# A change to a kernel

A Trainium2 kernel in Tile. Each change is traced through the code before it is run; then its result is given, and at the end why.

## The inputs

From the reference program:

~~~python
kernel_name = 'mk_adaln_attn_ffn_d1_seqx_r4_553b1d'
~~~

The reference program's inputs, by name, type and shape:

~~~text
x: float32 [8, 512, 256]
cond_1024: float32 [8, 256]
L0_cond_Wx: float32 [256, 256]
L0_cond_Wh: float32 [256, 256]
L0_cond_b: float32 [256]
L0_attn_A_log: float32 [64]
L0_attn_D: float32 [256]
L0_attn_C_re: float32 [256, 64]
L0_attn_C_im: float32 [256, 64]
L0_attn_log_dt: float32 [256]
L0_cond2_W_f: float32 [256, 256]
L0_cond2_b_f: float32 [256]
L0_cond2_W_i: float32 [256, 256]
L0_cond2_b_i: float32 [256]
L0_cond2_W_h: float32 [256, 256]
L0_cond2_b_h: float32 [256]
L0_ffn_router_w: float32 [256, 16]
L0_ffn_router_b: float32 [16]
L0_ffn_w_gate: float32 [16, 256, 352]
L0_ffn_w_up: float32 [16, 256, 352]
L0_ffn_w_down: float32 [16, 352, 256]
L0_ffn_sw_gate: float32 [256, 352]
L0_ffn_sw_up: float32 [256, 352]
L0_ffn_sw_down: float32 [352, 256]
~~~

## The kernel

This version passes the check below. Parts that the changes do not touch are left out, as marked.

~~~python
import numpy as np
from contextlib import ExitStack
import concourse.bass as bass
import concourse.tile as tile
from concourse import mybir
from concourse.masks import make_identity
F32 = mybir.dt.float32
F32R = mybir.dt.float32r
F16 = mybir.dt.float16
I32 = mybir.dt.int32
U32 = mybir.dt.uint32
AF = mybir.ActivationFunctionType
ALU = mybir.AluOpType
AX = mybir.AxisListType
PSUM = bass.MemoryType.PSUM
DRAM = bass.MemoryType.DRAM
B, T, D = 8, 512, 256
C, L, W, NCHEAP = 16, 32, 40, 20
NS = 64
CL = 64
GP = 16
NG = 128 // GP
E, F, CAP = 16, 352, 640
CARRY_TOL = 2e-6
WARM = 16
def body(tc, A, out, dbg=None):
    nc = tc.nc
    dbg = dbg or {}
    with ExitStack() as es:
        const = es.enter_context(tc.tile_pool(name="const", bufs=1))
        dram = es.enter_context(tc.tile_pool(name="dram", bufs=1, space=DRAM))
        ident = const.tile([128, 128], F32, name="ident")
        make_identity(nc, ident)
        idh = const.tile([128, 128], F16, name="idh")
        nc.vector.tensor_copy(idh, ident)
        h0T = const.tile([128, 2, B], F32, name="h0T")
        slab = es.enter_context(tc.tile_pool(name="slab", bufs=1))
# ... lines 38 to 41 left out
        if "x1" in dbg:
            nc.sync.dma_start(dbg["x1"].rearrange("(k p) b t -> p k b t", p=128), x1)
            return
        stage_ffn(tc, A, es, ident, h0T, x1, slab, dram, out, dbg)
def carry_differs(nc, pool, pt, ident, s0, end):
    df = pool.tile([128, 2, 120], F32, tag="df", name="df", bufs=1)
    nc.vector.tensor_tensor(df, s0[:, :, 8:128], end[:, :, 0:120], ALU.subtract)
    mx = pool.tile([128, 1], F32, tag="mx", name="mx", bufs=1)
    nc.vector.tensor_reduce(mx, df.rearrange("p k n -> p (k n)"), AX.X, ALU.max, apply_absolute_value=True)
    p = pt.tile([128, 512], F32, tag="pt", name="p")
    nc.tensor.transpose(p[0:1, 0:128], mx, ident)
    m1 = pool.tile([1, 1], F32, tag="m1", name="m1", bufs=1)
    nc.vector.tensor_reduce(m1, p[0:1, 0:128], AX.X, ALU.max)
    flag = pool.tile([1, 1], I32, tag="flag", name="flag", bufs=1)
    nc.vector.tensor_scalar(flag, m1, CARRY_TOL, None, ALU.is_gt)
    return flag
def stage_rnn_conv(tc, A, es, ident, idh, h0T, slab, dram, dbg):
    nc = tc.nc
    xp = es.enter_context(tc.tile_pool(name="xp", bufs=1))
    x32 = xp.tile([128, 2, L, 128], F32, name="x32")
    tabs = es.enter_context(tc.tile_pool(name="tabs", bufs=1))
    tw = es.enter_context(tc.tile_pool(name="tw", bufs=1))
    cst = es.enter_context(tc.tile_pool(name="cst", bufs=1))
    pt = es.enter_context(tc.tile_pool(name="pt", bufs=1, space=PSUM))
    NB = 3
    tab = [tabs.tile([128, 6, 2, GP * NS], F16, name=f"tab{i}") for i in range(NB)]
    xw = slab.tile([128, L, 2, 2, 128], F16, tag="A", name="xw")
    H = slab.tile([128, 2, T, 2, B], F16, tag="B", name="H")
    NA = W - L
    order = list(range(L - NA, L)) + list(range(0, L - NA))
    S = 256.0
    with ExitStack() as r:
        wk = r.enter_context(tc.tile_pool(name="wk", bufs=2))
        wp = r.enter_context(tc.tile_pool(name="wp", bufs=1))
        pr = r.enter_context(tc.tile_pool(name="pr", bufs=2, space=PSUM))
        pw = r.enter_context(tc.tile_pool(name="pw", bufs=3, space=PSUM))
# ... lines 78 to 82 left out
        wz = tw.tile([128, 256], F16, tag="t2", name="wz")
        nc.vector.memset(wz, 0.0)
        pz = pt.tile([128, 512], F32, tag="pt", name="pz")
        for _ in range(WARM):
            nc.tensor.matmul(pz[:, 0:256], wz[:, 0:128], wz, start=True, stop=True)
        def weight(nm, q, tag):
            w = tw.tile([128, 2, 256], F32, tag=tag, name="w")
            q.dma_start(w, A[nm].rearrange("(k p) n -> p k n", p=128))
            hi = wp.tile([128, 2, 256], F16, name="hi" + nm)
            lo = wp.tile([128, 2, 256], F16, name="lo" + nm)
            nc.vector.tensor_scalar(hi, w, S, None, ALU.mult)
            nc.vector.scalar_tensor_tensor(lo, w, S, hi, ALU.mult, ALU.subtract)
            return hi, lo
        wxh, wxl = weight("L0_cond_Wx", nc.scalar, "t1")
        bias = wp.tile([128, 2], F32, name="bias")
# ... lines 98 to 100 left out
        s0 = wp.tile([128, 2, 128], F32, name="s0")
        end = wp.tile([128, 2, 128], F32, name="end")
        def xprep():
            for g in range(L // 4):
                t0 = order[g * 4]
                xh = wk.tile([128, 2, 512], F16, tag="xh", name="xh")
                xl = wk.tile([128, 2, 512], F16, tag="xl", name="xl")
                for k in range(2):
                    xf = x32[:, k, t0:t0 + 4, :].rearrange("p t n -> p (t n)")
                    nc.vector.tensor_copy(xh[:, k, :], xf)
                    nc.vector.tensor_tensor(xl[:, k, :], xf, xh[:, k, :], ALU.subtract)
                yield
                for m in range(2):
                    p = pw.tile([128, 512], F32, tag="pw", name="pw")
                    seq = [(w, x, k) for (w, x) in ((wxh, xh), (wxl, xh), (wxh, xl)) for k in range(2)]
                    for n, (w, x, k) in enumerate(seq):
                        nc.tensor.matmul(p, w[:, k, m * 128:(m + 1) * 128], x[:, k, :], start=(n == 0), stop=(n == 5))
                    pv = p.rearrange("p (t n) -> p t n", t=4)
                    hi, lo = xw[:, t0:t0 + 4, 0, m, :], xw[:, t0:t0 + 4, 1, m, :]
                    nc.scalar.activation(hi, pv, AF.Identity, bias=bias[:, m:m + 1])
                    nc.vector.scalar_tensor_tensor(lo, pv, bias[:, m:m + 1], hi, ALU.add, ALU.subtract)
                    yield
        def state(full):
            st = []
            for z in range(2):
                hs = wk.tile([128, 2, 2, 64], F16, tag=f"hs{z}", name="hs")
                st.append((hs[:, 0], hs[:, 1], wk.tile([128, 2, 64], F32, tag=f"hf{z}", name="hf", bufs=1) if full else None))
            return st
        def state_H(t):
            st = []
            for z in range(2):
                hl = []
                for q in range(2):
                    o = H[:, q, L - 1 - t, :, :]
                    hl.append(bass.AP(tensor=o.tensor, offset=o.offset + (C - 1 - z * 8) * L * 16,
                                      ap=[list(o.ap[0]), [8, 2], [-16 * L, 8], [1, 8]]))
                st.append((hl[0], hl[1], wk.tile([128, 2, 64], F32, tag=f"hf{z}", name="hf", bufs=1)))
            return st
        pmm = InOrder(tc, nc.tensor.matmul)
        def lanes(v, lo):
            return v[:, :, lo:64] if len(v.shape) == 3 else v
        def step(tau, coff, hin, cheap, dst, keep=None):
            for z in range(2):
                lo, n = max(coff - z * 64, 0), 64 - max(coff - z * 64, 0)
                x0 = z * 64 + lo - coff
                ps = pr.tile([128, 2, 64], F32, tag=f"pr{z}", name="ps")
                seq = [(m, idh, xw[:, tau, q, m, x0:x0 + n]) for q in range(1 if cheap else 2) for m in range(2)]
                if hin is not None:
                    for w, q in [(whh, 0)] if cheap else [(whh, 0), (whl, 0), (whh, 1)]:
                        seq += [(m, w[:, k, m * 128:(m + 1) * 128], lanes(hin[z][q], lo)[:, k]) for k in range(2) for m in range(2)]
                for c, (m, w, v) in enumerate(seq):
                    pmm(ps[:, m, lo:64], w, v, start=(c == 0), stop=(c >= len(seq) - 2), skip_group_check=True)
                hi, low, hf = dst[z]
                like = lambda v: v.rearrange("p k (c b) -> p k c b", b=B) if len(hi.shape) == 4 else v
                nc.scalar.activation(lanes(hi, lo), like(ps[:, :, lo:64]), AF.Tanh, scale=1 / S)
                if hf is not None:
                    hv = keep[:, :, z * 64 + lo:z * 64 + 64] if keep is not None else hf[:, :, lo:64]
                    nc.scalar.activation(hv, ps[:, :, lo:64], AF.Tanh, scale=1 / S)
                    nc.vector.tensor_tensor(lanes(low, lo), like(hv), lanes(hi, lo), ALU.subtract)
        def main_phase(side=None):
            st = state(False)
            for z in range(2):
                src = s0[:, :, z * 64:(z + 1) * 64]
                nc.vector.tensor_copy(st[z][0], src)
                nc.vector.tensor_tensor(st[z][1], src, st[z][0], ALU.subtract)
            for t in range(L):
                nx = state_H(t)
                step(t, 0, st, False, nx, end if t == L - 1 else None)
                st = nx
                if side is not None:
                    side(t)
        prep = xprep()
        for _ in range(3):
            next(prep)
        tables = None
        steps = [(L - NA + w, 16) for w in range(NA)] + [(w, 8) for w in range(L)]
        st = None
        for n, (tau, coff) in enumerate(steps):
            next(prep, None)
            if n == 0:
                whh, whl = weight("L0_cond_Wh", nc.scalar, "t2")
            if n == 4:
                tables = s4d_tables(tc, A, cst, pt, ident, tab, dram)
                table_values, place = tables[0:2]
            if n > 4 and n % 10 == 5 and n // 10 < NB:
                hl = table_values(n // 10, tw, True)
                if n > 10:
                    nc.gpsimd.memset(tab[n // 10].rearrange("p a h n -> p (a h n)").bitcast(F32), 0.0)
                place(n // 10, hl, tab[n // 10])
            nx = state(n + 1 >= NCHEAP)
            if n == NA - 1:
                nc.vector.tensor_copy(nx[0][0][:, :, 8:16], h0T)
            step(tau, coff, st, n < NCHEAP, nx, s0 if n == len(steps) - 1 else None)
            st = nx
        nc.vector.tensor_copy(s0[:, :, 0:8], h0T)
        table_values, place, dec, mask = tables
        hl3 = []
        main_phase(lambda t: hl3.append(table_values(3, tw, True)) if t == 2 else None)
        flag = carry_differs(nc, wk, pt, ident, s0, end)
        fv = nc.values_load(flag[0:1, 0:1], min_val=0, max_val=1)
        with tc.If(fv > 0):
# ... lines 202 to 204 left out
    if "u" in dbg:
        uo = dbg["u"]
        for hl in range(2):
            for k in range(2):
                nc.sync.dma_start(uo[hl, k * 128:(k + 1) * 128], H[:, hl, :, k])
        return None
    U = slab.tile([128, 128, 2, 64], F16, tag="A", name="U")
    with ExitStack() as r:
        pu = r.enter_context(tc.tile_pool(name="pu", bufs=4, space=PSUM))
        n = 0
        for b in range(B):
            for hl in range(2):
                pp = pu.tile([128, 8, 128], F16, tag="pu", name="pp")
# ... lines 218 to 221 left out
                if n % 2 == 0:
                    nc.scalar.copy(U[:, :, hl, b * 8:(b + 1) * 8], src)
                else:
                    nc.vector.tensor_copy(U[:, :, hl, b * 8:(b + 1) * 8], src)
                n += 1
    Y = U.rearrange("p q l n -> p q (l n)").bitcast(F32)
    with ExitStack() as r:
        pg = r.enter_context(tc.tile_pool(name="pg", bufs=2, space=PSUM))
        py = r.enter_context(tc.tile_pool(name="py", bufs=2, space=PSUM))
        cw = r.enter_context(tc.tile_pool(name="cw", bufs=2))
        tw2 = r.enter_context(tc.tile_pool(name="tw2", bufs=1))
        t3 = slab.tile([128, 6, 2, GP * NS], F16, tag="B", name="t3")
        tab = tab + [t3]
        NB += 1
        fl = lambda t: t.rearrange("p q b c -> p (q b c)")
        nc.vector.memset(t3[:, 0:3], 0.0)
        nc.gpsimd.memset(t3[:, 3:6], 0.0)
        place(3, hl3[0], t3)
        vals = {4: table_values(4, tw2, False), 5: table_values(5, tw, False)}
        for g in range(NG * 2):
# ... lines 242 to 245 left out
            G = pg.tile([128, 8, 64], F32, tag="pg", name="G")
            Yp = py.tile([128, 8, 8, 8], F32, tag="py", name="Yp")
# ... lines 248 to 250 left out
            dm = cw.tile([128, 8, 8, 8], F32, tag="dm", name="dm")
            nc.gpsimd.tensor_tensor(dm, dec[:, g * 8:g * 8 + 8].unsqueeze(2).unsqueeze(3).broadcast_to([128, 8, 8, 8]),
                                    mask.unsqueeze(1).unsqueeze(1).broadcast_to([128, 8, 8, 8]), ALU.mult)
            S_ = cw.tile([128, 8, 8, 8], F32, tag="S", name="S")
            nc.vector.tensor_tensor_scan(fl(S_), fl(dm), G.rearrange("p q n -> p (q n)"), 0.0, ALU.mult, ALU.add)
            R = cw.tile([128, 2, 8, 8, 7], F16, tag="R", name="R")
            Sv = S_.rearrange("p q b c -> p (q b) c")[:, :, 0:7]
            Rv = R.rearrange("p l q b c -> p l (q b) c")
            nc.scalar.copy(Rv[:, 0], Sv)
            nc.vector.tensor_tensor(Rv[:, 1], Sv, Rv[:, 0], ALU.subtract)
            for q in range(8):
                yv = Yp[:, q].rearrange("p b c -> p (b c)")
                for n, (a, l) in enumerate(((0, 0), (1, 0), (0, 1))):
                    nc.tensor.matmul(yv, tv[:, a, q], U[:, g * 8 + q, l, :], start=(q == 0 and n == 0), stop=False, skip_group_check=True)
            for q in range(8):
                for n, (a, l) in enumerate(((0, 0), (1, 0), (0, 1))):
                    nc.tensor.matmul(Yp[:, q, :, 1:8], qv[:, a, q], R[:, l, q], start=False, stop=(n == 2), skip_group_check=True)
            nc.scalar.copy(Y[:, g * 8:(g + 1) * 8, :], Yp.rearrange("p q b c -> p q (b c)"))
            if z == 1 and gg + NB < NG:
                place(gg + NB, vals.pop(gg + NB), tb)
                if gg + NB + 2 < NG:
                    vals[gg + NB + 2] = table_values(gg + NB + 2, tw if gg % 2 else tw2, False)
        x1 = slab.tile([128, 2, B, T], F32, tag="B", name="x1")
        px = r.enter_context(tc.tile_pool(name="px", bufs=3, space=PSUM))
        xv = x32.rearrange("p k t (c r b) -> p k b c r t", r=2, b=B)
        for b in range(B):
            for c4 in range(2):
                p = px.tile([128, 4, 2, 64], F32, tag="px", name="p")
                for j in range(4):
                    nc.tensor.transpose(p[:, j].rearrange("p h t -> p (h t)"), Y[:, :, b * 8 + c4 * 4 + j], ident)
                for k in range(2):
                    nc.vector.tensor_tensor(
                        x1[:, k, b, c4 * 256:(c4 + 1) * 256].rearrange("p (c r t) -> p c r t", c=4, r=2),
                        p[:, :, k, :].rearrange("p c (r t) -> p c r t", r=2),
                        xv[:, k, b, c4 * 4:c4 * 4 + 4], ALU.add)
    return x1
def s4d_tables(tc, A, cst, pt, ident, tab, dram):
    nc = tc.nc
    dtp = cst.tile([128, 128], F32, name="dtp")
    dtrow = cst.tile([128, 128], F32, name="dtrow")
    arow = cst.tile([128, NS], F32, name="arow")
    acol = cst.tile([128, 1], F32, name="acol")
    ct = cst.tile([128, 128], F32, name="ct")
    dcol = cst.tile([128, 2], F32, name="dcol")
# ... lines 295 to 306 left out
    dec = cst.tile([128, 128], F32, name="dec")
    nc.scalar.activation(dec, dta, AF.Exp, scale=-float(CL))
    tcol = cst.tile([128, NS], F32, name="tcol")
    nc.gpsimd.iota(tcol, [[1, NS]], base=1, channel_multiplier=0, allow_small_or_imprecise_dtypes=True)
    ri = cst.tile([128, 1], I32, name="ri")
    nc.gpsimd.iota(ri, [[0, 1]], base=0, channel_multiplier=1)
    nc.vector.tensor_scalar(ri, ri, 1, None, ALU.arith_shift_right)
    scol = cst.tile([128, 1], F32, name="scol")
    nc.vector.tensor_copy(scol, ri)
    nc.vector.tensor_scalar(scol, scol, -1.0, None, ALU.mult)
    ones2 = cst.tile([128, 2], F16, name="ones2")
# ... lines 318 to 320 left out
    mask = cst.tile([128, 8], F32, name="mask")
    nc.vector.memset(mask, 1.0)
    nc.vector.memset(mask[:, 0:1], 0.0)
    clear = lambda t: t.rearrange("p a h n -> p (a h n)").bitcast(F32)
    nc.gpsimd.memset(clear(tab[0]), 0.0)
    k0 = cst.tile([128, 2], F32, name="k0")
    one2 = cst.tile([128, 2], F32, name="one2")
    nc.vector.tensor_copy(one2, ones2)
    p = pt.tile([128, 512], F32, tag="pt", name="p")
    nc.tensor.matmul(p[:, 0:2], ct, one2, start=True, stop=True)
    nc.vector.tensor_tensor(k0, p[:, 0:2], dcol, ALU.add)
    k0hl = cst.tile([128, 2, 2], F16, name="k0hl")
    nc.vector.tensor_copy(k0hl[:, 0, :], k0)
    nc.vector.tensor_tensor(k0hl[:, 1, :], k0, k0hl[:, 0, :], ALU.subtract)
    KR = 2 * CL + 1
    kd = dram.tile([NG, 2, 2, KR, GP], F16, name="kd")
# ... lines 337 to 340 left out
    def table_values(g, tw, early):
        f2 = lambda v: v.rearrange("p a b -> p (a b)")
        sub = nc.gpsimd.tensor_tensor if early else nc.vector.tensor_tensor
        cp = nc.vector.tensor_copy if early else nc.scalar.copy
        hl = tw.tile([128, 4, GP * NS], F16, tag="hl", name="hl")
        h4 = hl.rearrange("p a (n q) -> p a n q", q=GP)
        for z in range(2):
            ps = slice(g * GP + z * 8, g * GP + z * 8 + 8)
            bp = lambda v: v[:, ps].unsqueeze(1).broadcast_to([128, NS, 8])
            bn = lambda v: v.unsqueeze(2).broadcast_to([128, NS, 8])
            ph, pl, qh, ql = (h4[:, a, :, z * 8:z * 8 + 8] for a in range(4))
            t2 = tw.tile([128, NS, 8], F32, tag="t2", name="t2")
# ... lines 353 to 355 left out
            cp(qh, t2)
            sub(ql, t2, qh, ALU.subtract)
        pk = pt.tile([128, GP, 2], F32, tag="pt", name="pk")
        qv = hl.rearrange("p a (t q) -> p a q t", q=GP)
# ... lines 360 to 362 left out
        kh = tw.tile([CL, 2, 2, GP], F16, tag="kh", name="kh")
        pkv = pk[0:CL].rearrange("p q h -> p h q")
        nc.vector.tensor_copy(kh[:, :, 0, :], pkv)
        nc.vector.tensor_tensor(kh[:, :, 1, :], pkv, kh[:, :, 0, :], ALU.subtract)
        nc.sync.dma_start(kd[g, :, :, CL + 1:KR, :].rearrange("h l t q -> t (h l) q"), kh.rearrange("p h l q -> p (h l) q"))
        for z in range(2):
            ps = slice(g * GP + z * 8, g * GP + z * 8 + 8)
            ph, pl = (h4[:, a, :, z * 8:z * 8 + 8] for a in range(2))
            t1 = tw.tile([128, NS, 8], F32, tag="t1", name="t1")
# ... lines 372 to 374 left out
            cp(ph, t1)
            sub(pl, t1, ph, ALU.subtract)
        return hl
    def place(g, hl, dst):
        for h in range(2):
            nc.sync.dma_start(dst[h::2, 0:2, h, :], hl[h::2, 0:2])
            nc.sync.dma_start(dst[h * 64:(h + 1) * 64, 2:4, h, :], hl[h * 64:(h + 1) * 64, 2:4])
            sl = kd[g, h, 0].rearrange("t q -> (t q)")[0:CL * GP]
            ap = bass.AP(tensor=sl.tensor, offset=sl.offset + GP, ap=[[GP, 64], [KR * GP, 2], [1, CL * GP]])
            nc.sync.dma_start(dst[h::2, 4:6, h, :], ap)
    return table_values, place, dec, mask
class InOrder:
    def __init__(self, tc, fn, last=None):
        self.tc, self.fn, self.last = tc, fn, last if last is not None else []
    @classmethod
    def joined(cls, other, fn):
        return cls(other.tc, fn, other.last)
    def __call__(self, *args, **kw):
        ins = self.fn(*args, **kw)
        if self.last:
            self.tc.add_manual_dep(ins.ins, self.last.pop().ins.name, mybir.DependencyInfo(mybir.DependencyClass.NoSync, mybir.DependencyReason.DATA),
                                   reason="table sets of ScalarE in turn")
        self.last.append(ins)
        return ins
def split_r(copy, tt, hi, lo, src):
    copy(hi, src)
    tt(lo, src, hi.bitcast(F32), ALU.subtract)
def stage_mlp(nc, fg, wg, wu, wd):
    r = [fg.tile([128, 2, F], F32, tag=tag, name="r") for tag in "fg"] + [fg.tile([128, 3, 256], F32, tag="f", name="r")]
    for t, w in zip(r, (wg, wu)):
        nc.sync.dma_start(t, w.rearrange("(k p) f -> p k f", p=128))
    nc.sync.dma_start(r[2][:, 0:2, :], wd[0:256, :].rearrange("(k p) d -> p k d", p=128))
    nc.sync.dma_start(r[2][0:96, 2, :], wd[256:352, :])
    return r
def weight_tiles(wsp):
    return ([wsp.tile([128, 2, 2, F], F32R, tag=t, name=t) for t in ("gh", "gl")]
            + [wsp.tile([128, 3, 256], F32R, tag=t, name=t) for t in ("dh", "dl")])
def split_mlp(r, W, copy, tt):
    gh, gl, dh, dl = W
    for gu in range(2):
        for k in range(2):
            split_r(copy, tt, gh[:, k, gu], gl[:, k, gu], r[gu][:, k])
            yield
    for n, k in ((128, slice(0, 2)), (96, slice(2, 3))):
        split_r(copy, tt, dh[:n, k], dl[:n, k], r[2][:n, k])
        yield
def prep_mlp(nc, fg, wsp, wg, wu, wd):
    W = weight_tiles(wsp)
    for _ in split_mlp(stage_mlp(nc, fg, wg, wu, wd), W, nc.scalar.copy, nc.vector.tensor_tensor):
        pass
    return W
FCH = ((0, 128), (128, 128), (256, 96))
def gate_up(nc, pgu, wk, W, xh, xl, n, acth, actl, o0, q, tags, side=None):
    gh, gl = W[0], W[1]
    for j, (f0, fw) in enumerate(FCH):
        pq = []
        for gu in range(2):
            p = pgu.tile([128, 512], F32, tag=tags[gu], name="p")
            c = 0
            for k in range(2):
                for (w, x) in ((gh, xh), (gl, xh), (gh, xl)):
                    q.mm(p[:fw, :n], w[:, k, gu, f0:f0 + fw], x[:, k, :], start=(c == 0), stop=(c == 5))
                    c += 1
            pq.append(p)
        sg = wk.tile([128, 512], F32, tag="sg", name="sg")
        q.act(sg[:fw, :n], pq[0][:fw, :n], AF.Silu)
        ac = sg
        q.tt(ac[:fw, :n], sg[:fw, :n], pq[1][:fw, :n], ALU.mult)
        q.copy(acth[:fw, j, o0:o0 + n], ac[:fw, :n])
        q.tt(actl[:fw, j, o0:o0 + n], ac[:fw, :n], acth[:fw, j, o0:o0 + n].bitcast(F32), ALU.subtract)
        if side:
            side(j)
class Free:
    def __init__(self, nc, act=None):
        self.mm, self.tp = nc.tensor.matmul, nc.tensor.transpose
        self.act, self.copy, self.tt = act or nc.scalar.activation, nc.scalar.copy, nc.vector.tensor_tensor
class Queues:
    def __init__(self, tc):
        nc = tc.nc
        self.mm = InOrder(tc, nc.tensor.matmul)
        self.tp = InOrder.joined(self.mm, nc.tensor.transpose)
        self.act = InOrder(tc, nc.scalar.activation)
        self.copy = InOrder.joined(self.act, nc.scalar.copy)
        self.tt = InOrder(tc, nc.vector.tensor_tensor)
        self.pool = InOrder(tc, nc.gpsimd.indirect_dma_start)
def down(mm, p, W, acth, actl, o0, stop):
    dh, dl = W[2], W[3]
    c = 0
    for j, (f0, fw) in enumerate(FCH):
        for (a, w) in ((acth, dh), (acth, dl), (actl, dh)):
            mm(p, a[:fw, j, o0:o0 + 128], w[:fw, j, :], start=(c == 0), stop=(stop and c == 8))
            c += 1
NT = B * T // 128
TRASH = B * T
def stage_ffn(tc, A, es, ident, h0T, x1, slab, dram, out, dbg):
    nc = tc.nc
    wsp = es.enter_context(tc.tile_pool(name="wsp", bufs=1))
    fg = es.enter_context(tc.tile_pool(name="fg", bufs=4))
    cs = es.enter_context(tc.tile_pool(name="cs2", bufs=1))
    hidT = slab.tile([128, 2, B, T], F32, tag="A", name="hidT")
    hidd = dram.tile([TRASH + 128, D], F32, name="hidd")
    rw = cs.tile([128, 2, E], F32, name="rw")
    nc.sync.dma_start(rw, A["L0_ffn_router_w"].rearrange("(k p) e -> p k e", p=128))
    rb = cs.tile([128, E], F32, name="rb")
    nc.gpsimd.dma_start(rb, A["L0_ffn_router_b"].partition_broadcast(128))
    ioh = cs.tile([128, 128], F16, name="ioh")
    nc.gpsimd.iota(ioh, [[1, 128]], base=0, channel_multiplier=0, allow_small_or_imprecise_dtypes=True)
    ioe = cs.tile([128, E], F32, name="ioe")
    nc.gpsimd.iota(ioe, [[1, E]], base=0, channel_multiplier=0, allow_small_or_imprecise_dtypes=True)
    pcol = cs.tile([128, 1], F32, name="pcol")
    nc.gpsimd.iota(pcol, [[0, 1]], base=0, channel_multiplier=1, allow_small_or_imprecise_dtypes=True)
    tri = cs.tile([128, 128], F16, name="tri")
    nc.vector.tensor_scalar(tri, ioh, pcol, None, ALU.is_gt)
    ones = cs.tile([128, 128], F16, name="ones")
    nc.vector.memset(ones, 1.0)
    p2048 = cs.tile([128, 1], F32, name="p2048")
    nc.vector.tensor_scalar(p2048, pcol, 2048.0, None, ALU.add)
    tokv = cs.tile([128, NT], F32, name="tokv")
    nc.gpsimd.iota(tokv[:, 0:NT // 2], [[128, NT // 2]], base=-2048, channel_multiplier=1, allow_small_or_imprecise_dtypes=True)
    nc.gpsimd.iota(tokv[:, NT // 2:NT], [[128, NT // 2]], base=1, channel_multiplier=1, allow_small_or_imprecise_dtypes=True)
    one32 = cs.tile([128, 1], F32, name="one32")
    nc.vector.memset(one32, 1.0)
    one32 = one32.broadcast_to([128, T])
    acc = cs.tile([128, E], F16, name="acc")
    nc.vector.memset(acc, 0.0)
    with tc.tile_pool(name="zp", bufs=1) as zp:
        zrow = zp.tile([128, D], F32, name="zrow")
# ... lines 502 to 504 left out
    idx = cs.tile([128, E * CAP // 128], I32, name="idx")
    wsl = cs.tile([128, E * CAP // 128], F32, name="wsl")
    arms = cs.tile([1, E], I32, name="arms")
    with ExitStack() as s2:
        W0 = _gates_and_shared(tc, A, s2, ident, h0T, x1, hidT, hidd, out, cs, fg, wsp,
                          (rw, rb, ioh, ioe, p2048, tri, ones, tokv, one32, acc, idx, wsl, arms), dbg)
    if "hidT" in dbg:
        nc.sync.dma_start(dbg["hidT"].rearrange("(k p) b t -> p k b t", p=128), hidT)
        return
    _experts(tc, A, ident, hidd, out, fg, wsp, slab, W0, idx, wsl, arms)
def _gates_and_shared(tc, A, es, ident, h0T, x1, hidT, hidd, out, cs, fg, wsp, K, dbg):
    nc = tc.nc
    rw, rb, ioh, ioe, p2048, tri, ones, tokv, one32, acc, idx, wsl, arms = K
    GROUPS = [(0,), (1, 2), (3, 4), (5, 6), (7,)]
    gwp = es.enter_context(tc.tile_pool(name="gwp", bufs=1))
    onp = es.enter_context(tc.tile_pool(name="onp", bufs=1))
    sm = es.enter_context(tc.tile_pool(name="sm", bufs=1))
    wk = es.enter_context(tc.tile_pool(name="wk2", bufs=1))
    wk2 = es.enter_context(tc.tile_pool(name="wk3", bufs=2))
    swp = es.enter_context(tc.tile_pool(name="swp", bufs=1))
    pg = es.enter_context(tc.tile_pool(name="pg2", bufs=4, space=PSUM))
    pd = es.enter_context(tc.tile_pool(name="pd", bufs=2, space=PSUM))
    prt = es.enter_context(tc.tile_pool(name="prt", bufs=1, space=PSUM))
    pmap = es.enter_context(tc.tile_pool(name="pmap", bufs=1, space=PSUM))
    gw = {}
    for nm in "fih":
        hi = gwp.tile([128, 2, 256], F32R, name="gwh" + nm)
        lo = gwp.tile([128, 2, 256], F32R, name="gwl" + nm)
        tmp = fg.tile([128, 2, 256], F32, tag="g", name="gtmp")
        nc.sync.dma_start(tmp, A["L0_cond2_W_" + nm].rearrange("(k p) h -> p k h", p=128))
        for k in range(2):
            split_r(nc.scalar.copy, nc.vector.tensor_tensor, hi[:, k], lo[:, k], tmp[:, k])
        gw[nm] = (hi, lo)
    gb = gwp.tile([128, 3, 2], F32, name="gb")
    for j, nm in enumerate("fih"):
        nc.sync.dma_start(gb[:, j, :], A["L0_cond2_b_" + nm])
    SW = []
    mp = pmap.tile([128, 240], F32, name="mp")
    fl = lambda t: t.rearrange("p a b -> p (a b)")
    tact = InOrder(tc, nc.scalar.activation)
    tload = InOrder.joined(tact, nc.scalar.preload_act_table_set)
    state = {}
    def gates_a(b):
        xh = wk2.tile([128, 2, T], F32R, tag="xh", name="xh")
        xl = wk2.tile([128, 2, T], F32R, tag="xl", name="xl")
        nc.scalar.copy(xh, x1[:, :, b, :])
        nc.gpsimd.tensor_tensor(xl, x1[:, :, b, :], xh.bitcast(F32), ALU.subtract)
        def mm(nm, m):
            p = pg.tile([128, T], F32, tag="pg", name="p")
            hi, lo = gw[nm]
            c = 0
            for (w, x) in ((hi, xh), (lo, xh), (hi, xl)):
                for k in range(2):
                    nc.tensor.matmul(p, w[:, k, m * 128:(m + 1) * 128], x[:, k, :], start=(c == 0), stop=(c == 5))
                    c += 1
            return p
        f = fg.tile([128, 2, T], F32, tag="f", name="f")
        g = fg.tile([128, 2, T], F32, tag="g", name="g")
# ... lines 563 to 570 left out
    def gates_b1(bs):
        for b in bs:
            f, g = state[b]
            tact(fl(g), fl(g), AF.Ln)
            tact(fl(f), fl(f), AF.Ln)
        for b in bs:
            f, g = state[b]
            for m in range(2):
                nc.gpsimd.tensor_tensor(f[:, m], f[:, m], g[:, m], ALU.subtract)
                nc.vector.tensor_tensor_scan(f[:, m], one32, f[:, m], 0.0, ALU.mult, ALU.add)
                nc.gpsimd.tensor_tensor(g[:, m, 1:T], g[:, m, 1:T], f[:, m, 0:T - 1], ALU.add)
    def gates_b2(bs):
        for b in bs:
            f, g = state[b]
            i = hidT[:, :, b, :]
            for m in range(2):
                tact(g[:, m], g[:, m], AF.Exp, bias=f[:, m, T - 1:T], scale=-1.0)
                nc.vector.tensor_tensor(i[:, m], i[:, m], g[:, m], ALU.mult)
                nc.vector.tensor_tensor_scan(g[:, m], one32, i[:, m], 0.0, ALU.mult, ALU.add)
            tact(fl(f), fl(f), AF.Exp)
            for m in range(2):
                nc.vector.scalar_tensor_tensor(i[:, m], f[:, m], h0T[:, m, b:b + 1], g[:, m], ALU.mult, ALU.add)
            del state[b]
    def hid_rows(b):
        for z in range(2):
            pq = pd.tile([128, 2, 2, 128], F32, tag="pt", name="pq")
            for j in range(2):
                for k in range(2):
                    nc.tensor.transpose(pq[:, j, k], hidT[:, k, b, (2 * z + j) * 128:(2 * z + j + 1) * 128], ident)
            ht = wk.tile([128, 2, 256], F32, tag="ht", name="ht")
            nc.scalar.copy(ht.rearrange("p j d -> p (j d)"), pq.rearrange("p j k d -> p (j k d)"))
            r0 = b * T + z * 256
            nc.sync.dma_start(hidd[r0:r0 + 256, :].rearrange("(j p) d -> p j d", p=128), ht)
    def route1(bs):
        NJ = 4 * len(bs)
        lp = prt.tile([128, NJ, E], F32, tag="lp", name="lp")
# ... lines 607 to 609 left out
        lg = sm.tile([128, NJ, E], F32, tag="lg", name="lg", bufs=2)
        nc.vector.tensor_tensor(lg, lp, rb.unsqueeze(1).broadcast_to([128, NJ, E]), ALU.add)
        mx = sm.tile([128, NJ, 8], F32, tag="mx", name="mx")
        mi = sm.tile([128, NJ, 8], U32, tag="mi", name="mi")
        for j in range(NJ):
            nc.vector.max(mx[:, j], lg[:, j])
            nc.vector.max_index(mi[:, j], mx[:, j], lg[:, j])
        nc.vector.tensor_tensor(lg, lg, mx[:, :, 0:1].broadcast_to([128, NJ, E]), ALU.subtract)
        pv = sm.tile([128, NJ, 2], F32, tag="pv", name="pv", bufs=2)
        nc.vector.tensor_tensor(pv, mx[:, :, 0:2], mx[:, :, 0:1].broadcast_to([128, NJ, 2]), ALU.subtract)
        ix = sm.tile([128, NJ, 2], F32, tag="ix", name="ix")
        nc.vector.tensor_copy(ix, mi[:, :, 0:2])
        oh = sm.tile([128, NJ * 2, E], F32, tag="oh", name="oh")
        nc.vector.tensor_tensor(oh, fl(ix).unsqueeze(2).broadcast_to([128, NJ * 2, E]),
                                ioe.unsqueeze(1).broadcast_to([128, NJ * 2, E]), ALU.is_equal)
        ohs = sm.tile([128, NJ, E], F16, tag="ohs", name="ohs")
        ov = oh.rearrange("p (j k) e -> p j k e", k=2)
        nc.vector.tensor_tensor(ohs, ov[:, :, 0], ov[:, :, 1], ALU.add)
        pp = prt.tile([128, NJ, E], F32, tag="lp", name="pp")
# ... lines 629 to 632 left out
        tot = sm.tile([128, E], F32, tag="tot", name="tot")
# ... lines 634 to 637 left out
        pos = sm.tile([128, NJ * 2], F32, tag="pos", name="pos")
        nc.vector.tensor_reduce(pos, oh, AX.X, ALU.add)
        ge = sm.tile([128, NJ * 2], F32, tag="ge", name="ge")
        nc.vector.tensor_scalar(ge, pos, CAP - 0.5, 20480.0, ALU.is_gt, ALU.mult)
        nc.vector.tensor_tensor(pos, pos, ge, ALU.add)
        nc.vector.scalar_tensor_tensor(pos, fl(ix), float(CAP), pos, ALU.mult, ALU.add)
        si = sm.tile([128, 2, NJ * 2], I32, tag="si", name="si")
        nc.vector.tensor_copy(si[:, 0], pos)
        nc.vector.tensor_scalar(si[:, 1], si[:, 0], 7, None, ALU.arith_shift_right)
        nc.vector.tensor_scalar(si[:, 0], si[:, 0], 127, None, ALU.bitwise_and)
        sf = sm.tile([128, 2, NJ * 2], F16, tag="sf", name="sf", bufs=2)
        nc.vector.tensor_copy(sf, si)
        return lg, pv, sf
    def route2(bs, st):
        lg, pv, sf = st
        NJ = 4 * len(bs)
        tact(fl(lg), fl(lg), AF.Exp)
        tact(fl(pv), fl(pv), AF.Exp)
        z = sm.tile([128, NJ, 1], F32, tag="z", name="z")
# ... lines 657 to 663 left out
        val = sm.tile([128, NJ * 2, 3], F16, tag="val", name="val")
        nc.vector.tensor_copy(val[:, :, 0].rearrange("p (j k) -> p j k", k=2),
                              tokv[:, bs[0] * 4:bs[0] * 4 + NJ].unsqueeze(2).broadcast_to([128, NJ, 2]))
        nc.vector.tensor_copy(val[:, :, 1], fl(pv))
        nc.vector.tensor_tensor(val[:, :, 2], fl(pv), val[:, :, 1], ALU.subtract)
        QH = 4
        for z in range(NJ * 2 // QH):
            qs = slice(z * QH, (z + 1) * QH)
            a1 = onp.tile([128, QH, 128], F16, tag="a1", name="a1")
            nc.vector.tensor_tensor(a1, ioh.unsqueeze(1).broadcast_to([128, QH, 128]),
                                    sf[:, 0, qs].unsqueeze(2).broadcast_to([128, QH, 128]), ALU.is_equal)
            o1 = onp.tile([128, QH, 80], F16, tag="o1", name="o1")
            nc.vector.tensor_tensor(o1, ioh[:, 0:80].unsqueeze(1).broadcast_to([128, QH, 80]),
                                    sf[:, 1, qs].unsqueeze(2).broadcast_to([128, QH, 80]), ALU.is_equal)
            b1 = onp.tile([128, QH, 3, 80], F16, tag="b1", name="b1")
            nc.vector.tensor_tensor(b1, o1.unsqueeze(2).broadcast_to([128, QH, 3, 80]),
                                    val[:, qs].unsqueeze(3).broadcast_to([128, QH, 3, 80]), ALU.mult)
            for q in range(QH):
                nc.tensor.matmul(mp, a1[:, q], b1[:, q].rearrange("p v c -> p (v c)"), start=(bs[0] == 0 and z == 0 and q == 0),
                                 stop=(bs[-1] == B - 1 and z == NJ * 2 // QH - 1 and q == QH - 1))
    def shared(b):
        hh = wk2.tile([128, 2, T], F32R, tag="xh", name="hh")
        hl = wk2.tile([128, 2, T], F32R, tag="xl", name="hl")
        nc.scalar.copy(hh, hidT[:, :, b, :])
        nc.vector.tensor_tensor(hl, hidT[:, :, b, :], hh.bitcast(F32), ALU.subtract)
        acth = wk2.tile([128, 3, T], F32R, tag="acth", name="acth")
        actl = wk2.tile([128, 3, T], F32R, tag="actl", name="actl")
        gate_up(nc, pg, wk2, SW, hh, hl, T, acth, actl, 0, Free(nc, tact), ("pg", "pg"))
        nc.gpsimd.tensor_tensor(x1[:, :, b, :], x1[:, :, b, :], hidT[:, :, b, :], ALU.add)
        for z in range(2):
            y = wk.tile([128, 2, 256], F32, tag="y", name="y")
            p = pd.tile([128, 2, 256], F32, tag="pt", name="p")
            for j in range(2):
                t0 = (2 * z + j) * 128
                tmm = InOrder(tc, nc.tensor.matmul) if j == 0 else tmm
                down(tmm, p[:, j], SW, acth, actl, t0, True)
                for k in range(2):
                    tmm(p[:, j, k * 128:(k + 1) * 128], x1[:, k, b, t0:t0 + 128], ident, start=False, stop=True, skip_group_check=True)
            nc.scalar.copy(y.rearrange("p j d -> p (j d)"), p.rearrange("p j d -> p (j d)"))
            r0 = b * T + z * 256
            nc.sync.dma_start(out[r0:r0 + 256, :].rearrange("(j p) d -> p j d", p=128), y)
    LNEXP = "natural_log_exp_and_others"
    rt = {}
    n = len(GROUPS)
    def gates(g):
        for b in GROUPS[g]:
            gates_a(b)
    def hidden(g):
        gates_b2(GROUPS[g])
        if g + 1 < n:
            gates_b1(GROUPS[g + 1])
        if g:
            route2(GROUPS[g - 1], rt.pop(g - 1))
        rt[g] = route1(GROUPS[g])
        for b in GROUPS[g]:
            hid_rows(b)
# ... lines 720 to 739 left out
    t0 = cs.tile([128, 80], F32, name="t0")
    t1 = cs.tile([128, 80], F32, name="t1")
# ... lines 742 to 748 left out
    ct = prt.tile([128, 2, 80], F32, tag="lp", name="ct")
    nc.tensor.matmul(ct[0:1, 0, 0:E], ones[:, 0:1], acc, start=True, stop=True)
    arm = cs.tile([1, E, NBK - 1], F32, name="arm")
    for z in range(NBK - 1):
        nc.vector.tensor_scalar(arm[:, :, z], ct[0:1, 0, 0:E], 128.5 + 128 * z, None, ALU.is_gt)
    armf = cs.tile([1, E], F32, name="armf")
# ... lines 755 to 757 left out
    pool_q = nc.gpsimd.indirect_dma_start
    rows = []
    for e in range(2):
        rows.append(row_tiles(fg))
        for j in range(NBK):
            gather(pool_q, hidd, idx, e * NBK + j, rows[e][j])
    for b in late + list(GROUPS[-1]):
        shared(b)
    return W0, rows, pool_q
NBK = CAP // 128
PRI = 1000
def row_tiles(fg):
    ra = fg.tile([128, 4, D], F32, tag="f", name="ra")
    rb = fg.tile([128, D], F32, tag="g", name="rb")
    return [ra[:, j] for j in range(4)] + [rb]
def gather(pool_q, hidd, idx, blk, row):
    pool_q(out=row, out_offset=None, in_=hidd[:, :],
           in_offset=bass.IndirectOffsetOnAxis(ap=idx[:, blk:blk + 1], axis=0))
AHEAD = 5
HD = 256
def _experts(tc, A, ident, hidd, out, fg, wsp, slab, W0, idx, wsl, arms):
    nc = tc.nc
    with ExitStack() as es:
        xe = es.enter_context(tc.tile_pool(name="xe", bufs=2))
        wso = es.enter_context(tc.tile_pool(name="wso", bufs=1))
        ap = es.enter_context(tc.tile_pool(name="ap", bufs=1))
        wk = es.enter_context(tc.tile_pool(name="wk4", bufs=2))
        yp = es.enter_context(tc.tile_pool(name="yp", bufs=6))
        gp = es.enter_context(tc.tile_pool(name="gp", bufs=AHEAD * NBK))
        pgu = es.enter_context(tc.tile_pool(name="pgu2", bufs=2, space=PSUM))
        pd = es.enter_context(tc.tile_pool(name="pd2", bufs=2, space=PSUM))
        ptt = es.enter_context(tc.tile_pool(name="ptt2", bufs=2, space=PSUM))
        def to_channels(rows, q):
            xh = xe.tile([128, 2, CAP], F32R, tag="xh", name="xh")
            xl = xe.tile([128, 2, CAP], F32R, tag="xl", name="xl")
            for j in range(NBK):
                p = ptt.tile([128, 2, 128], F32, tag="pt", name="p")
                for k in range(2):
                    q.tp(p[:, k, :], rows[j][:, k * 128:(k + 1) * 128], ident)
                sl = slice(j * 128, (j + 1) * 128)
                q.copy(xh[:, :, sl], p)
                q.tt(xl[:, :, sl], p, xh[:, :, sl].bitcast(F32), ALU.subtract)
                yield xh, xl
        def stage(e):
            return stage_mlp(nc, fg, *(A["L0_ffn_w_" + nm][e] for nm in ("gate", "up", "down"))) if e < E else None
        def third():
            n = (2 * 2 * F, 3 * 256)
            w = slab.tile([128, 2 * sum(n)], F32R, tag="A", name="w3")
            o = (0, n[0], 2 * n[0], 2 * n[0] + n[1], 2 * sum(n))
            v = [w[:, o[i]:o[i + 1]] for i in range(4)]
            return [t.rearrange("p (k g f) -> p k g f", k=2, g=2) for t in v[:2]] + [t.rearrange("p (k d) -> p k d", k=3) for t in v[2:]]
        def tiles(e):
            return third() if e % 3 == 2 else weight_tiles((wsp, wso)[e % 3])
        W0, rows, pool_q = W0
        free = Free(nc)
        def ask(e, j, fn):
            if e < E and j < NBK:
                gather(fn, hidd, idx, e * NBK + j, rows[e][j])
        _, arm = nc.values_load_multi_w_load_instructions(arms[0:1, :], min_val=0, max_val=NBK - 1)
        for x in to_channels(rows[0], free):
            pass
        Ws = {0: W0, 1: tiles(1)}
        for _ in split_mlp(stage(1), Ws[1], free.copy, free.tt):
            pass
        staged = stage(2)
        for e in range(2, AHEAD):
            rows.append([gp.tile([128, D], F32, tag="rows", name="r") for _ in range(NBK)])
            for j in range(NBK):
                ask(e, j, pool_q)
        for e in range(E):
            xh, xl = x
            W = Ws.pop(e)
            act = [[ap.tile([128, 3, n], F32R, tag=f"act{z}{h}", name="act") for h in range(2)] for z, n in enumerate((HD, CAP - HD))]
            def up(c0, c1, q, side=None):
                z = c0 >= HD
                gate_up(nc, pgu, wk, W, xh[:, :, c0:c1], xl[:, :, c0:c1], c1 - c0, act[z][0], act[z][1], c0 - HD * z, q, ("gu0", "gu1"), side)
            def block(j, q):
                z = j * 128 >= HD
                p = pd.tile([128, 256], F32, tag="pd", name="p")
                down(q.mm, p, W, act[z][0], act[z][1], j * 128 - HD * z, True)
                y = yp.tile([128, D], F32, tag="y", name="y")
                blk = e * NBK + j
                q.act(y, p, AF.Copy, scale=wsl[:, blk:blk + 1])
                q.pool(out=out[:, :], out_offset=bass.IndirectOffsetOnAxis(ap=idx[:, blk:blk + 1], axis=0),
                       in_=y, in_offset=None, compute_op=ALU.add)
            q = Queues(tc)
            turn = to_channels(rows[e + 1], q) if e + 1 < E else iter(())
            def side(j):
                nonlocal x
                for _ in range((1, 2, 2)[j]):
                    x = next(turn, x)
            up(0, HD, q, side)
            now, staged = staged, stage(e + 3)
            if e + 2 < E:
                Ws[e + 2] = tiles(e + 2)
            if e + AHEAD < E:
                rows.append([gp.tile([128, D], F32, tag="rows", name="r") for _ in range(NBK)])
            for z in tc.Switch({nc.tensor.engine: arm[e], nc.scalar.engine: arm[e], nc.vector.engine: arm[e], nc.gpsimd.engine: arm[e]}, NBK):
                q = Queues(tc)
                sp = split_mlp(now, Ws[e + 2], q.copy, q.tt) if e + 2 < E else iter(())
                if z > 1:
                    next(sp, None)
                    next(sp, None)
                    up(HD, (z + 1) * 128, q)
                ask(e + AHEAD, 0, q.pool)
                for j in range(z + 1):
                    block(j, q)
                    next(sp, None)
                    ask(e + AHEAD, j + 1, q.pool)
                for j in range(z + 2, NBK):
                    ask(e + AHEAD, j, q.pool)
                for _ in sp:
                    pass
_INS = ['x', 'cond_1024', 'L0_cond_Wx', 'L0_cond_Wh', 'L0_cond_b', 'L0_attn_A_log', 'L0_attn_D', 'L0_attn_C_re',
        'L0_attn_log_dt', 'L0_cond2_W_f', 'L0_cond2_b_f', 'L0_cond2_W_i', 'L0_cond2_b_i', 'L0_cond2_W_h',
        'L0_cond2_b_h', 'L0_ffn_router_w', 'L0_ffn_router_b', 'L0_ffn_w_gate', 'L0_ffn_w_up', 'L0_ffn_w_down',
        'L0_ffn_sw_gate', 'L0_ffn_sw_up', 'L0_ffn_sw_down']
def laid_out(inputs):
    r = {k: np.asarray(inputs[k]) for k in _INS}
    r["x"] = r["x"].reshape(B, C, L, D).transpose(3, 2, 1, 0).reshape(D, L, C * B)
    r["cond_1024"] = r["cond_1024"].reshape(B, 2, 128).transpose(2, 1, 0)
    r["L0_attn_C_re"] = r["L0_attn_C_re"].reshape(2, 128, NS).transpose(0, 2, 1).reshape(128, 128)
    for nm in ("L0_cond_b", "L0_attn_D", "L0_cond2_b_f", "L0_cond2_b_i", "L0_cond2_b_h"):
        r[nm] = r[nm].reshape(2, 128).T
    for nm in ("L0_cond2_W_f", "L0_cond2_W_i", "L0_cond2_W_h"):
        r[nm] = r[nm].T
    return {k: np.ascontiguousarray(v) for k, v in r.items()}
def kernel(**inputs):
    import concourse.bacc as bacc
# ... lines 887 to 889 left out
    for name, a in laid_out(inputs).items():
        arrays[f"in_{name}_dram"] = a
        aps[name] = nc.dram_tensor(f"in_{name}_dram", a.shape, mybir.dt.from_np(a.dtype), kind="ExternalInput").ap()
    out = nc.dram_tensor("out_dram", (B * T + 128, D), F32, kind="ExternalOutput").ap()
    with tile.TileContext(nc, schedule_with_timeline_sim=True) as tc:
        body(tc, aps, out)
    r = run_bass_kernel_spmd(nc, [arrays], core_ids=[0])
    return r.results[0]["out_dram"][:B * T].reshape(B, T, D)
~~~

## The check

Each version is built for the chip and then run in the instruction-level simulator with its race detector on. The run must end, and the outputs must be finite and agree with the reference within bounds. A version can fail by a data race, a semaphore race, a deadlock, NaN or inf, wrong values, a read of memory that it has not written, or a refusal by the build. The simulator fills memory that was never written with NaN and refuses most reads of bytes that still belong to an earlier tile. Tile gives a tile its slot at its first write; tiles of one tag take their slots in the order in which the code first writes them, while other ready work may be reordered; a deadlock over slots is found when the kernel is built. The race detector takes semaphore waits and drains, with what follows from them, as order. Queue order serves between TensorE's matmuls and transposes, except in the row-tile case below; on another engine it does not order a compute instruction's write after an earlier compute instruction's read, whatever the distance. It also counts as data races, when nothing orders them, two engines on one PSUM bank and 32-partition quadrant, reads included; two matmuls from different row tiles of one tiling mode into one bank and quadrant; and two Pool instructions in which different Q7 cores both read or both write the same 16 partitions, the cores being counted from each operand's start partition. A wait on an engine's compute instruction covers its earlier compute instructions. Most reads of SBUF or PSUM bytes last written under another tensor's name are refused, padding included.

## Change 1, to the kernel above

~~~diff
--- before.py
+++ after.py
@@ -773,7 +773,7 @@
 def gather(pool_q, hidd, idx, blk, row):
     pool_q(out=row, out_offset=None, in_=hidd[:, :],
            in_offset=bass.IndirectOffsetOnAxis(ap=idx[:, blk:blk + 1], axis=0))
-AHEAD = 5
+AHEAD = 4
 HD = 256
 def _experts(tc, A, ident, hidd, out, fg, wsp, slab, W0, idx, wsl, arms):
     nc = tc.nc
@@ -783,21 +783,19 @@
         ap = es.enter_context(tc.tile_pool(name="ap", bufs=1))
         wk = es.enter_context(tc.tile_pool(name="wk4", bufs=2))
         yp = es.enter_context(tc.tile_pool(name="yp", bufs=6))
-        gp = es.enter_context(tc.tile_pool(name="gp", bufs=AHEAD * NBK))
+        gp = es.enter_context(tc.tile_pool(name="gp", bufs=(AHEAD + 1) * NBK))
         pgu = es.enter_context(tc.tile_pool(name="pgu2", bufs=2, space=PSUM))
         pd = es.enter_context(tc.tile_pool(name="pd2", bufs=2, space=PSUM))
         ptt = es.enter_context(tc.tile_pool(name="ptt2", bufs=2, space=PSUM))
-        def to_channels(rows, q):
-            xh = xe.tile([128, 2, CAP], F32R, tag="xh", name="xh")
-            xl = xe.tile([128, 2, CAP], F32R, tag="xl", name="xl")
-            for j in range(NBK):
-                p = ptt.tile([128, 2, 128], F32, tag="pt", name="p")
-                for k in range(2):
-                    q.tp(p[:, k, :], rows[j][:, k * 128:(k + 1) * 128], ident)
-                sl = slice(j * 128, (j + 1) * 128)
-                q.copy(xh[:, :, sl], p)
-                q.tt(xl[:, :, sl], p, xh[:, :, sl].bitcast(F32), ALU.subtract)
-                yield xh, xl
+        def xtiles():
+            return [xe.tile([128, 2, CAP], F32R, tag=t, name=t) for t in ("xh", "xl")]
+        def to_channels(x, j, row, q):
+            p = ptt.tile([128, 2, 128], F32, tag="pt", name="p")
+            for k in range(2):
+                q.tp(p[:, k, :], row[:, k * 128:(k + 1) * 128], ident)
+            xh, xl = (t[:, :, j * 128:(j + 1) * 128] for t in x)
+            q.copy(xh, p)
+            q.tt(xl, p, xh.bitcast(F32), ALU.subtract)
         def stage(e):
             return stage_mlp(nc, fg, *(A["L0_ffn_w_" + nm][e] for nm in ("gate", "up", "down"))) if e < E else None
         def third():
@@ -814,8 +812,9 @@
             if e < E and j < NBK:
                 gather(fn, hidd, idx, e * NBK + j, rows[e][j])
         _, arm = nc.values_load_multi_w_load_instructions(arms[0:1, :], min_val=0, max_val=NBK - 1)
-        for x in to_channels(rows[0], free):
-            pass
+        x = xtiles()
+        for j in range(NBK):
+            to_channels(x, j, rows[0][j], free)
         Ws = {0: W0, 1: tiles(1)}
         for _ in split_mlp(stage(1), Ws[1], free.copy, free.tt):
             pass
@@ -841,12 +840,15 @@
                 q.pool(out=out[:, :], out_offset=bass.IndirectOffsetOnAxis(ap=idx[:, blk:blk + 1], axis=0),
                        in_=y, in_offset=None, compute_op=ALU.add)
             q = Queues(tc)
-            turn = to_channels(rows[e + 1], q) if e + 1 < E else iter(())
-            def side(j):
-                nonlocal x
-                for _ in range((1, 2, 2)[j]):
-                    x = next(turn, x)
-            up(0, HD, q, side)
+            last = e + 1 == E
+            nx = None if last else xtiles()
+            if last:
+                up(0, 128, q)
+                up(128, HD, q)
+                block(0, q)
+            else:
+                up(0, HD, q, lambda j: [to_channels(nx, t, rows[e + 1][t], q) for t in (range(j, NBK, 3) if e == 0 else range(j, min(j + 1, 2)))])
+            x = nx
             now, staged = staged, stage(e + 3)
             if e + 2 < E:
                 Ws[e + 2] = tiles(e + 2)
@@ -854,13 +856,23 @@
                 rows.append([gp.tile([128, D], F32, tag="rows", name="r") for _ in range(NBK)])
             for z in tc.Switch({nc.tensor.engine: arm[e], nc.scalar.engine: arm[e], nc.vector.engine: arm[e], nc.gpsimd.engine: arm[e]}, NBK):
                 q = Queues(tc)
+                if last:
+                    for j in range(2, z + 1):
+                        to_channels((xh, xl), j, rows[e][j], q)
+                    for j in range(2, z + 1):
+                        up(j * 128, (j + 1) * 128, q)
+                        block(j - 1, q)
+                    if z:
+                        block(z, q)
+                    continue
                 sp = split_mlp(now, Ws[e + 2], q.copy, q.tt) if e + 2 < E else iter(())
-                if z > 1:
-                    next(sp, None)
-                    next(sp, None)
-                    up(HD, (z + 1) * 128, q)
                 ask(e + AHEAD, 0, q.pool)
+                for j in range(2, z + 1) if e > 1 else ():
+                    to_channels((xh, xl), j, rows[e][j], q)
                 for j in range(z + 1):
+                    if j == 1 and z > 1:
+                        next(sp, None)
+                        up(HD, (z + 1) * 128, q)
                     block(j, q)
                     next(sp, None)
                     ask(e + AHEAD, j + 1, q.pool)
~~~

### Trace

1. Hunks in order, without judgement.
 - `AHEAD = 4`: gather distance. `bufs=(AHEAD + 1) * NBK`: tag "rows" in pool gp.
 - `xtiles()` takes "xh"/"xl" from xe (2 slots each). `to_channels` becomes a plain function for one block, using tag "pt" in ptt, PE, ACT and DVE.
 - Prologue: converts 5 blocks of `rows[0]`.
 - Side work: all of `rows[1]` at e=0, later only blocks 0 and 1 of `rows[e + 1]`. The last expert runs two `up` calls and `block(0)` before the Switch.
 - Arm: the last expert has its own body with `continue`. Otherwise the gather comes first, then conversion of blocks 2..z for e > 1, and `up(HD, ...)` moves to j == 1.

2. Space. Before, gp had 5*5 = 25 slots; now (4+1)*5 = 25. xe and ptt keep their tags and sizes. PSUM: pgu2 has two tags with two slots (4 banks), pd2 has 2, ptt2 has 2, which is 8 of 8 and unchanged. Nothing grows.

3. Is every xh block that is read also written, under that tile? e=0: the prologue writes 0..4. For e=1 the lambda at e=0 runs `range(j, NBK, 3)`: j=0 gives 0, 3; j=1 gives 1, 4; j=2 gives 2. All five are written, and `if e > 1` skips conversion at e=1, consistently. For e=2, at e=1 `range(j, min(j+1,2))` gives 0, then 1, then empty. `up(0, HD)` at e=2 reads columns 0..255, which are blocks 0 and 1. In arm z=3, `range(2, 4)` writes blocks 2 and 3, and `up(HD, 512)` reads 256..511. For z=0 or 1 nothing further is read. Unconverted columns stay unwritten but have no reader, so no NaN enters here.

4. The last expert. At e=14 `nx` is the tile for 15, and blocks 0 and 1 are converted. At e=15 `nx = None`, but `xh, xl = x` was unpacked at the loop head, so the arm's `(xh, xl)` is still the tile. `up(0,128)` writes act[0] 0..127; `up(128, HD)` has o0 = 128 and writes 128..255. `block(0)` reads 0..127. Arm z=0 adds nothing; z=1 adds block(1); z=4 runs up 2, block 1, up 3, block 2, up 4, block 3, block 4. For j=3, c0=384 and o0=128, inside the 384 columns of act[1]. Each of blocks 0..z is scattered exactly once, and each block's activations precede it.

5. Ordinary arm. For z=0: gather 0, block(0), gather 1, then 2..4. For z=4: gather 0, conversions 2, 3, 4, block(0), gather 1, then at j=1 `up(HD, 640)`, block(1), and so on. `block(0)` and `block(1)` read act[0], written before the Switch; block(2) reads act[1] after `up`. The gathers cover 0..4 in every arm, since `ask` drops j = 5. The split generator is drained by `for _ in sp`, so Ws[e+2] is complete in every arm.

6. Do the gather rows have slots? `rows[e+4]` is first written in Switch e. At e=2 the live groups are rows 2..6, less blocks 0 and 1 of `rows[2]` and `rows[3]`: 21 tiles, while rows[2][2..4] are still to be read in that same Switch. At e=3 `rows[7]` needs 5 slots; rows[2] had its last possible reader in Switch 2, an earlier unit. At e=11, rows[15] needs 5 slots, and rows[10] was finished in Switch 10. A pool of 20 would have stalled; 25 does not. `rows` itself has indices through e+4 before use, and `rows[e+1]` always exists.

7. fg slots (4 per tag). `rows[0]` and `rows[1]` hold one "f" each; a stage holds two "f" and one "g". At e=0, `stage(3)` needs two "f": stage(2) holds two, rows[0] and stage(1) are free, and rows[1] was fully converted inside `up` just before. At e=1, stage(4) uses the slots of stage(2), split in Switch 0. The special case for e == 0 keeps the Switch-time reads away from fg, so no slot is held by rows[1] across stage(4). No cycle.

8. xe slots. nx of iteration e is expert e+1's tile, and needs the slot of expert e-1, whose last access is Switch e-1. Two slots are enough, although tile e is now also written in Switch e.

9. Can the NoSync chains deadlock? Within an arm, PE goes tp 2, tp 3, tp 4, then block(0)'s matmuls. The third transpose waits for ptt slot 0, released by copy 2 on ACT and tt 2 on DVE. ACT's chain issues copy 2 first and DVE's tt 2 first; neither needs a later PE instruction. In the arm, Pool's first gather needs no slot released in the same Switch. Its scatter waits for y, which waits for PE and ACT in trace order. y has 6 slots, and each scatter frees one. All edges go forward in trace order.

10. Races. `q.copy(xh, p)` on ACT and `q.tt(xl, p, xh.bitcast(F32), ...)` on DVE read one PSUM bank. The Trainium skill's PSUM page counts reads against reads as a collision. Here tt also reads the xh slice that copy writes, so Tile makes DVE wait for the copy. The next transpose into that slot waits for both readers through the tile release. Transposes read rows that Pool DMA filled four iterations earlier; that dependency goes through the row tile and the DMA's semaphore, not queue order.

11. The scatter outside the Switch. `block(0)` at e=15 accumulates into `out` after Switch 14's scatters and before those in Switch 15. The Trainium skill's DMA page warns that an accumulate beside another access to the same bytes loses updates unless the earlier semaphore is waited for. All use the same `out[:, :]`, so Tile has write-after-write edges both ways; the trash rows are included in that pattern.

12. Operands and Python. `up(128, HD)` is n=128, the same width as the old z=2 call `up(HD, 384)`. Transposes are float32 with `ident`, to a float32 PSUM tile. Only the four listed Switch engines appear in the arms; `stage` on SP stays outside. The lambda is called inside `up`, before `q` and `x` are rebound. `continue` merely moves to the next arm. For e=15, z=0 the arm is empty; no printed line forbids that, though the builder's handling is unseen.

13. Left out in part: gate_up, body and route1 among others on the list. The tail of `_gates_and_shared` that computes `arms` is also elided. The meaning of arm z as "blocks 0..z" is taken from the old arm's `block` loop, and the new code scatters the same set.

14. Weighing: no fault was found. The riskiest new access is the transpose of `rows[e][j]` inside the Switch while `rows[e + AHEAD]` is being gathered. It is closed by `bufs=(AHEAD + 1) * NBK`, which holds groups e..e+4. The remaining doubt is the empty arm and dependencies carried across arms. A pass is forecast.

Verdict before the run: it passes the check (chance of passing: 80 in 100).

### Result

The version passed the check.

## Why change 1 passed

A near version deadlocked:

~~~text
DeadlockException: Deadlock detected!
Tile r_12527 (needed by I-12530, InstDMACopy from kernel.py::405) is waiting for a slot of tag 'g' of pool 'fg' (bufs=4); all of that tag's slots are held by r_10577, r_11228, r_11876, r_9956.
Tile r_11227 (needed by I-11230, InstDMACopy from kernel.py::405) is waiting for a slot of tag 'f' of pool 'fg' (bufs=4); all of that tag's slots are held by r_10576, r_10578, r_9955, r_9957.
[cut]
~~~

From that version to this one:

~~~diff
--- before.py
+++ after.py
@@ -774,5 +774,5 @@
     pool_q(out=row, out_offset=None, in_=hidd[:, :],
            in_offset=bass.IndirectOffsetOnAxis(ap=idx[:, blk:blk + 1], axis=0))
-AHEAD = 5
+AHEAD = 4
 HD = 256
 def _experts(tc, A, ident, hidd, out, fg, wsp, slab, W0, idx, wsl, arms):
@@ -784,5 +784,5 @@
         wk = es.enter_context(tc.tile_pool(name="wk4", bufs=2))
         yp = es.enter_context(tc.tile_pool(name="yp", bufs=6))
-        gp = es.enter_context(tc.tile_pool(name="gp", bufs=AHEAD * NBK))
+        gp = es.enter_context(tc.tile_pool(name="gp", bufs=(AHEAD + 1) * NBK))
         pgu = es.enter_context(tc.tile_pool(name="pgu2", bufs=2, space=PSUM))
         pd = es.enter_context(tc.tile_pool(name="pd2", bufs=2, space=PSUM))
~~~

The riskiest point is the gather rows. The change moves the transposes of blocks 2 to 4 of `rows[e]` into Switch e, where `ask(e + AHEAD, ...)` also gathers. Groups e to e+AHEAD can then be needed in one Switch. With `AHEAD = 4` and `bufs=(AHEAD + 1) * NBK`, 25 slots hold `rows[2]` to `rows[6]` at e=2. Later, `rows[e + 4]` needs 5 slots, and the last readers of `rows[e - 1]` lie in Switch e-1.

The near version has `AHEAD = 5` and `bufs=AHEAD * NBK`, also 25 slots. At e=2, `rows[2]` to `rows[7]` are 30 tiles. Blocks 0 and 1 of `rows[2]` and `rows[3]` are finished, so 26 must fit. Gather 4 of `rows[7]` needs a slot still read in the same Switch, which Tile schedules as one unit.

The printed message names only pool `fg`, and gp is not in the uncut part. Likely the stuck Switch cannot split its staged weights. Two stages then hold all four `f` slots, a third waits for `f` and a fifth for `g`, as the tile numbers suggest. The two versions differ only in these two lines.

The original kernel had `AHEAD = 5` and 25 slots too. It was protected because `turn` finished all five blocks of `rows[e + 1]` before Switch e.

On a chip. No chip run of this version is shown, and a pass in the simulator leaves that open.

The trace in hindsight. Step 6 decided it: groups e to e+4 fit in 25 slots, and the last readers of `rows[e - 1]` lie in an earlier Switch. Step 7 recounts correctly: a stage takes two `f` tiles and one `g`.

Step 10 is false in "filled four iterations earlier". Blocks 0 and 1 of `rows[e + 1]` are transposed in iteration e, three after their gather in Switch e-3, and groups 2 and 3 are gathered before the loop. The dependency through the row tile holds all the same.

The result settles step 12's doubt about the empty last arm, and step 14's about dependencies across arms, for the build and for the arms that the simulated run took. Step 13 rested on left-out lines for `arms`, and it is false in naming `gate_up` as left out in part: that function is printed whole. Step 6's stall with 20 slots is not run.

To carry over. When reads of a gathered tile move into a Switch that also gathers ahead, count every group from the one still read to the one being gathered, and check that the pool holds them all or that the reused slots had their last reader in an earlier Switch.
